# First hand-synchronised version of the whole layer: Mamba block with transposed scan read-out, then the FP4-quantised gated FFN

A Trainium2 kernel in raw Bass, reviewed for correctness before it was run.

## The reference

~~~python
import numpy as np
import jax
import jax.numpy as jnp
def _softmax(x, axis=-1):
    return jax.nn.softmax(x, axis=axis)
def _gelu(x):
    return jax.nn.gelu(x, approximate=True)
def _silu(x):
    return jax.nn.silu(x)
def _sigmoid(x):
    return jax.nn.sigmoid(x)
def _layernorm(x, axis=-1, eps=1e-05):
    m = jnp.mean(x, axis=axis, keepdims=True)
    v = jnp.var(x, axis=axis, keepdims=True)
    return (x - m) / jnp.sqrt(v + eps)
def _scatter_add(tgt, idx, src, axis=0):
    return tgt.at[idx].add(src)
def _segment_sum(src, seg, n):
    return jax.ops.segment_sum(src, seg, n)
kernel_name = 'mk_sandwich_d1_jaxref_r8_ddaade'
def setup_inputs(seed: int=0):
    np.random.seed(seed)
    _w = jnp.asarray
    def _L0_attn_setup():
        import jax, jax.numpy as jnp
        import numpy as np
        from jax import lax
        D_MODEL = 128
        D_STATE = 16
        D_CONV = 4
        EXPAND = 2
        D_INNER = EXPAND * D_MODEL
        DT_RANK = (D_MODEL + 15) // 16
        B, L = (2, 256)
        EPS = 1e-05
        def _layernorm(x, g, b):
            mu = jnp.mean(x, axis=-1, keepdims=True)
            var = jnp.mean(jnp.square(x - mu), axis=-1, keepdims=True)
            return (x - mu) * lax.rsqrt(var + EPS) * g + b
        def _causal_dwconv(u, w, b):
            din, dc = w.shape
            up = jnp.pad(u, ((0, 0), (dc - 1, 0), (0, 0)))
            k = w.T[:, None, :]
            out = lax.conv_general_dilated(up, k, (1,), 'VALID', dimension_numbers=('NWC', 'WIO', 'NWC'), feature_group_count=din)
            return out + b
        def _mamba(h, in_proj_w, conv_w, conv_b, x_proj_w, dt_w, dt_b, A_log, D, out_proj_w):
            xz = h @ in_proj_w
            u, z = jnp.split(xz, 2, axis=-1)
            u = jax.nn.silu(_causal_dwconv(u, conv_w, conv_b))
            x_dbl = u @ x_proj_w
            dt, Bm, Cm = jnp.split(x_dbl, [DT_RANK, DT_RANK + D_STATE], axis=-1)
            delta = jax.nn.softplus(dt @ dt_w + dt_b)
            A = -jnp.exp(A_log)
            dA = jnp.exp(jnp.einsum('bld,dn->bldn', delta, A))
            dBu = jnp.einsum('bld,bln,bld->bldn', delta, Bm, u)
            def step(hst, inp):
                dA_t, dBu_t, C_t = inp
                hst = dA_t * hst + dBu_t
                y = jnp.einsum('bdn,bn->bd', hst, C_t)
                return (hst, y)
            h0 = jnp.zeros((u.shape[0], D_INNER, D_STATE), u.dtype)
            _, ys = lax.scan(step, h0, (dA.transpose(1, 0, 2, 3), dBu.transpose(1, 0, 2, 3), Cm.transpose(1, 0, 2)))
            y = ys.transpose(1, 0, 2) + u * D
            y = y * jax.nn.silu(z)
            return y @ out_proj_w
        key = jax.random.key(seed)
        ks = jax.random.split(key, 12)
        s = 0.02
        inp = {'x': jax.random.normal(ks[0], (B, L, D_MODEL), jnp.float32), 'ln_g': jnp.ones((D_MODEL,), jnp.float32), 'ln_b': jnp.zeros((D_MODEL,), jnp.float32), 'sq_w': jax.random.normal(ks[1], (D_MODEL, D_MODEL), jnp.float32) * s, 'sq_b': jnp.zeros((D_MODEL,), jnp.float32), 'srw_w': jax.random.normal(ks[2], (D_MODEL, D_MODEL), jnp.float32) * s, 'srw_b': jnp.zeros((D_MODEL,), jnp.float32), 'res_scale': jnp.ones((1,), jnp.float32), 'in_proj_w': jax.random.normal(ks[3], (D_MODEL, 2 * D_INNER), jnp.float32) * s, 'conv_w': jax.random.normal(ks[4], (D_INNER, D_CONV), jnp.float32) * 0.1, 'conv_b': jnp.zeros((D_INNER,), jnp.float32), 'x_proj_w': jax.random.normal(ks[5], (D_INNER, DT_RANK + 2 * D_STATE), jnp.float32) * s, 'dt_w': jax.random.normal(ks[6], (DT_RANK, D_INNER), jnp.float32) * s, 'dt_b': jnp.full((D_INNER,), -4.6, jnp.float32), 'A_log': jnp.log(jnp.broadcast_to(jnp.arange(1, D_STATE + 1, dtype=jnp.float32), (D_INNER, D_STATE))), 'D': jnp.ones((D_INNER,), jnp.float32), 'out_proj_w': jax.random.normal(ks[7], (D_INNER, D_MODEL), jnp.float32) * s}
        return inp
    _L0_attn_in = _L0_attn_setup()
    def _L0_ffn_setup():
        import jax, jax.numpy as jnp
        import numpy as np
        BLOCK = 16
        _GRID = jnp.array([0.0, 0.5, 1.0, 1.5, 2.0, 3.0, 4.0, 6.0], dtype=jnp.float32)
        _MID = jnp.array([0.25, 0.75, 1.25, 1.75, 2.5, 3.5, 5.0], dtype=jnp.float32)
        def fp4_quant_dequant(x):
            shape = x.shape
            xb = x.reshape(shape[:-1] + (shape[-1] // BLOCK, BLOCK))
            scale = jnp.max(jnp.abs(xb), axis=-1, keepdims=True) / 6.0
            scale = jnp.maximum(scale, jnp.float32(1e-12))
            xn = xb / scale
            idx = jnp.searchsorted(_MID, jnp.abs(xn))
            q = _GRID[idx] * jnp.sign(xn) * scale
            return q.reshape(shape)
        def fp4_linear(x, w):
            xq = fp4_quant_dequant(x)
            wq = fp4_quant_dequant(w)
            return jnp.einsum('bsk,nk->bsn', xq, wq)
        key = jax.random.key(seed)
        k1, k2, k3, k4 = jax.random.split(key, 4)
        H, I = (128, 352)
        x = jax.random.normal(k1, (4, 512, H), dtype=jnp.float32)
        w_gate = jax.random.normal(k2, (I, H), dtype=jnp.float32) * 0.02
        w_up = jax.random.normal(k3, (I, H), dtype=jnp.float32) * 0.02
        w_down = jax.random.normal(k4, (H, I), dtype=jnp.float32) * 0.02
        return {'x': x, 'w_gate': w_gate, 'w_up': w_up, 'w_down': w_down}
    _L0_ffn_in = _L0_ffn_setup()
    _d = {'L0_attn_x': _L0_attn_in['x'], 'L0_attn_ln_g': _L0_attn_in['ln_g'], 'L0_attn_ln_b': _L0_attn_in['ln_b'], 'L0_attn_sq_w': _L0_attn_in['sq_w'], 'L0_attn_sq_b': _L0_attn_in['sq_b'], 'L0_attn_srw_w': _L0_attn_in['srw_w'], 'L0_attn_srw_b': _L0_attn_in['srw_b'], 'L0_attn_res_scale': _L0_attn_in['res_scale'], 'L0_attn_in_proj_w': _L0_attn_in['in_proj_w'], 'L0_attn_conv_w': _L0_attn_in['conv_w'], 'L0_attn_conv_b': _L0_attn_in['conv_b'], 'L0_attn_x_proj_w': _L0_attn_in['x_proj_w'], 'L0_attn_dt_w': _L0_attn_in['dt_w'], 'L0_attn_dt_b': _L0_attn_in['dt_b'], 'L0_attn_A_log': _L0_attn_in['A_log'], 'L0_attn_D': _L0_attn_in['D'], 'L0_attn_out_proj_w': _L0_attn_in['out_proj_w'], 'L0_ffn_w_gate': _L0_ffn_in['w_gate'], 'L0_ffn_w_up': _L0_ffn_in['w_up'], 'L0_ffn_w_down': _L0_ffn_in['w_down']}
    _x0 = _d['L0_attn_x']
    _d['L0_attn_x'] = jax.random.normal(jax.random.fold_in(jax.random.key(seed), 1), (4, 512, 128), dtype=_x0.dtype)
    del _x0
    return _d
def reference(L0_attn_x, L0_attn_ln_g, L0_attn_ln_b, L0_attn_sq_w, L0_attn_sq_b, L0_attn_srw_w, L0_attn_srw_b, L0_attn_res_scale, L0_attn_in_proj_w, L0_attn_conv_w, L0_attn_conv_b, L0_attn_x_proj_w, L0_attn_dt_w, L0_attn_dt_b, L0_attn_A_log, L0_attn_D, L0_attn_out_proj_w, L0_ffn_w_gate, L0_ffn_w_up, L0_ffn_w_down):
    def _L0_attn_ref(x, ln_g, ln_b, sq_w, sq_b, srw_w, srw_b, res_scale, in_proj_w, conv_w, conv_b, x_proj_w, dt_w, dt_b, A_log, D, out_proj_w):
        import jax, jax.numpy as jnp
        import numpy as np
        from jax import lax
        D_MODEL = 128
        D_STATE = 16
        D_CONV = 4
        EXPAND = 2
        D_INNER = EXPAND * D_MODEL
        DT_RANK = (D_MODEL + 15) // 16
        B, L = (2, 256)
        EPS = 1e-05
        def _layernorm(x, g, b):
            mu = jnp.mean(x, axis=-1, keepdims=True)
            var = jnp.mean(jnp.square(x - mu), axis=-1, keepdims=True)
            return (x - mu) * lax.rsqrt(var + EPS) * g + b
        def _causal_dwconv(u, w, b):
            din, dc = w.shape
            up = jnp.pad(u, ((0, 0), (dc - 1, 0), (0, 0)))
            k = w.T[:, None, :]
            out = lax.conv_general_dilated(up, k, (1,), 'VALID', dimension_numbers=('NWC', 'WIO', 'NWC'), feature_group_count=din)
            return out + b
        def _mamba(h, in_proj_w, conv_w, conv_b, x_proj_w, dt_w, dt_b, A_log, D, out_proj_w):
            xz = h @ in_proj_w
            u, z = jnp.split(xz, 2, axis=-1)
            u = jax.nn.silu(_causal_dwconv(u, conv_w, conv_b))
            x_dbl = u @ x_proj_w
            dt, Bm, Cm = jnp.split(x_dbl, [DT_RANK, DT_RANK + D_STATE], axis=-1)
            delta = jax.nn.softplus(dt @ dt_w + dt_b)
            A = -jnp.exp(A_log)
            dA = jnp.exp(jnp.einsum('bld,dn->bldn', delta, A))
            dBu = jnp.einsum('bld,bln,bld->bldn', delta, Bm, u)
            def step(hst, inp):
                dA_t, dBu_t, C_t = inp
                hst = dA_t * hst + dBu_t
                y = jnp.einsum('bdn,bn->bd', hst, C_t)
                return (hst, y)
            h0 = jnp.zeros((u.shape[0], D_INNER, D_STATE), u.dtype)
            _, ys = lax.scan(step, h0, (dA.transpose(1, 0, 2, 3), dBu.transpose(1, 0, 2, 3), Cm.transpose(1, 0, 2)))
            y = ys.transpose(1, 0, 2) + u * D
            y = y * jax.nn.silu(z)
            return y @ out_proj_w
        residual = x
        h = _layernorm(x, ln_g, ln_b)
        h = h + (h @ sq_w + sq_b)
        y = _mamba(h, in_proj_w, conv_w, conv_b, x_proj_w, dt_w, dt_b, A_log, D, out_proj_w)
        y = y * (y @ srw_w + srw_b)
        return residual + res_scale * y
    def _L0_ffn_ref(x, w_gate, w_up, w_down):
        import jax, jax.numpy as jnp
        import numpy as np
        BLOCK = 16
        _GRID = jnp.array([0.0, 0.5, 1.0, 1.5, 2.0, 3.0, 4.0, 6.0], dtype=jnp.float32)
        _MID = jnp.array([0.25, 0.75, 1.25, 1.75, 2.5, 3.5, 5.0], dtype=jnp.float32)
        def fp4_quant_dequant(x):
            shape = x.shape
            xb = x.reshape(shape[:-1] + (shape[-1] // BLOCK, BLOCK))
            scale = jnp.max(jnp.abs(xb), axis=-1, keepdims=True) / 6.0
            scale = jnp.maximum(scale, jnp.float32(1e-12))
            xn = xb / scale
            idx = jnp.searchsorted(_MID, jnp.abs(xn))
            q = _GRID[idx] * jnp.sign(xn) * scale
            return q.reshape(shape)
        def fp4_linear(x, w):
            xq = fp4_quant_dequant(x)
            wq = fp4_quant_dequant(w)
            return jnp.einsum('bsk,nk->bsn', xq, wq)
        gate = fp4_linear(x, w_gate)
        y = fp4_linear(x, w_up)
        h = jax.nn.silu(gate) * y
        return fp4_linear(h, w_down)
    x = L0_attn_x
    x = x + _layernorm(_L0_attn_ref(_layernorm(x, axis=-1), L0_attn_ln_g, L0_attn_ln_b, L0_attn_sq_w, L0_attn_sq_b, L0_attn_srw_w, L0_attn_srw_b, L0_attn_res_scale, L0_attn_in_proj_w, L0_attn_conv_w, L0_attn_conv_b, L0_attn_x_proj_w, L0_attn_dt_w, L0_attn_dt_b, L0_attn_A_log, L0_attn_D, L0_attn_out_proj_w), axis=-1)
    x = x + _layernorm(_L0_ffn_ref(_layernorm(x, axis=-1), L0_ffn_w_gate, L0_ffn_w_up, L0_ffn_w_down), axis=-1)
    return x
_drawn_inputs = setup_inputs
def setup_inputs(seed=0):
    import zlib
    import numpy as np
    out = dict(_drawn_inputs(seed))
    spreads = {'L0_attn_ln_g': (1.0, 0.6),
     'L0_attn_ln_b': (0.0, 0.8),
     'L0_attn_sq_b': (0.0, 0.8),
     'L0_attn_srw_b': (0.0, 0.8),
     'L0_attn_conv_b': (0.0, 0.8),
     'L0_attn_dt_b': (-4.599999904632568, 0.6),
     'L0_attn_D': (1.0, 0.6)}
    factors = {'L0_attn_sq_w': 8.0,
     'L0_attn_srw_w': 8.0,
     'L0_attn_in_proj_w': 8.0,
     'L0_attn_conv_w': 8.0,
     'L0_attn_x_proj_w': 8.0,
     'L0_attn_dt_w': 8.0,
     'L0_attn_A_log': 8.0,
     'L0_attn_out_proj_w': 8.0}
    for name, (base, spread) in spreads.items():
        noise = np.random.default_rng([zlib.crc32(name.encode()), seed]).standard_normal(out[name].shape)
        drawn = base * np.exp(spread * noise) if base else spread * noise
        out[name] = jnp.asarray(drawn.astype(out[name].dtype))
    for name, factor in factors.items():
        out[name] = (out[name] * factor).astype(out[name].dtype)
    return out
~~~

## The kernel

A first version; none has passed the check yet.

The kernel computes both halves of the layer on one core, with explicit semaphores between the five engines and sequences handled in groups of two. The causal convolution is folded into the input projection as four shifted matmuls. The selective scan runs one state at a time on the Vector engine; its result is transposed, weighted by C per time step, transposed back and summed over the states in PSUM. FP4 rounding adds and subtracts a magnitude-dependent constant, and one SBUF arena and the eight PSUM banks are reused from phase to phase.

~~~python
import concourse.bass as bass
from concourse import mybir
from contextlib import ExitStack
def mamba_fp4_sandwich_kernel(nc, x_d, ln_g, ln_b, sq_w, sq_b, srw_w, srw_b, res_scale, in_proj_w, conv_w,
                              conv_b, x_proj_w, dt_w, dt_b, A_log, D_skip, out_proj_w, w_gate, w_up, w_down,
                              out_d):
    fp32 = mybir.dt.float32
    i32 = mybir.dt.int32
    ALU = mybir.AluOpType
    ACT = mybir.ActivationFunctionType
    AX = mybir.AxisListType
    B, L, DM = x_d.shape
    P = 128
    DI = in_proj_w.shape[1] // 2
    DT = DI // P
    NS = A_log.shape[1]
    TAPS = conv_w.shape[1]
    R = dt_w.shape[0]
    C = L // P
    F = w_gate.shape[0]
    FT = [(i, min(P, F - i)) for i in range(0, F, P)]
    NF = len(FT)
    BLK = 16
    LB = DM // BLK * C
    HB = F // BLK * C
    WW = 2 * NF * DM + F
    WB = WW // BLK
    EPS = 1e-5
    MAGIC = float(2 ** 22)
    FLOOR = 1.5 * MAGIC
    NUDGE = 1.0 + 2.0 ** -22
    G = 2
    ctx = ExitStack()
    with ctx:
        ctx.enter_context(nc.allow_non_contiguous_dma(reason="parameter vectors as columns"))
        def sb(name, shape, dt=fp32):
            return ctx.enter_context(nc.sbuf_tensor(name, shape, dt))
        def sem(name):
            return ctx.enter_context(nc.semaphore(name))
        bank = [ctx.enter_context(nc.psum_tensor(f"bank{i}", [P, 512], fp32)) for i in range(8)]
        lng = sb("lng", [P, 1])
        lnb = sb("lnb", [P, 1])
        sqb = sb("sqb", [P, 1])
        srwb = sb("srwb", [P, 1])
        rsc = sb("rsc", [P, 1])
        convb = sb("convb", [P, DT])
        convbh = sb("convbh", [P, DT])
        dtb = sb("dtb", [P, DT])
        dsk = sb("dsk", [P, DT])
        negA = sb("negA", [P, DT, NS])
        sqw = sb("sqw", [P, DM])
        srww = sb("srww", [P, DM])
        inw = sb("inw", [P, 2 * DI])
        convw = sb("convw", [P, DI, TAPS])
        tapw = sb("tapw", [P, TAPS, DI])
        xpw = sb("xpw", [P, DT, R + 2 * NS])
        dtw = sb("dtw", [R, DI])
        outw = sb("outw", [P, DT, DM])
        wraw = sb("wraw", [P, WW])
        wM = sb("wM", [P, WW])
        wt = sb("wt", [P, WW])
        wguT = sb("wguT", [P, 2, F])
        wdT = sb("wdT", [P, NF, DM])
        ident = sb("ident", [P, P])
        minus_half = sb("minus_half", [P, C])
        xs = sb("xs", [P, B * C, DM])
        h0 = sb("h0", [P, B * C, DM])
        hn = sb("hn", [P, B * C, DM])
        u = sb("u", [P, B, DT, L])
        zs = sb("zs", [P, B, DT, L])
        delta = sb("delta", [P, B, DT, L])
        du = sb("du", [P, B, DT, L])
        Ct = sb("Ct", [P, B, C, NS])
        dtB = sb("dtB", [R + NS, B, L])
        stats = sb("stats", [P, C, 6])
        mv = sb("mv", [P, B, C, 2])
        ve = sb("ve", [P, B, C])
        rstd = sb("rstd", [P, B, C])
        BR = 4
        Bbc = sb("Bbc", [P, 2, BR, L])
        scratch = nc.dram_tensor("b_rows", (B, NS, L), fp32, kind="Internal").ap()
        arena = sb("arena", [P, 14 * 1024])
        at = [0]
        def take(shape, restart=False):
            if restart:
                at[0] = 0
            n = 1
            for s in shape:
                n *= s
            v = arena[:, at[0]:at[0] + n]
            at[0] += n
            names = "abc"[:len(shape)]
            spec = " ".join(names)
            return v.rearrange(f"p ({spec}) -> p {spec}", **dict(zip(names[1:], shape[1:])))
        th = take([G, DT, L], True)
        half = take([G, DT, L])
        xb = take([G, DT, L])
        ex = take([G, DT, L])
        lg = take([G, DT, L])
        dd = take([G, DT, L])
        h1T = take([G, L])
        hT = take([G, L])
        dB = take([3, DT, L], True)
        hs = take([3, DT, L])
        hc = take([2, C, DI])
        y2T, y3T, hfM, hft = (delta[:, i] for i in range(4))
        hfT = take([G, L], True)
        gth = take([G, F])
        hh = take([G, C * F])
        hM = take([G, C * F])
        ht = take([G, C * F])
        hqT = take([NF, L])
        amax = sb("amax", [P, HB])
        recip = sb("recip", [P, HB])
        nsc_hf = sb("nsc_hf", [P, G, LB])
        nsc_hh = sb("nsc_hh", [P, G, HB])
        nsc_w = sb("nsc_w", [P, WB])
        x_in = [sem(f"x_in{b}") for b in range(B)]
        b_out = [sem(f"b_out{b}") for b in range(B)]
        b_in = [sem(f"b_in{i}") for i in range(2)]
        names = ("par_in w_in out_done const_ready link_v link_g tap_ready a_ready "
                 "mv1 rs1 mv2 rs2 hn_ready hnT_ready h1T_ready sq_ready hT_ready conv_ready ug_ready u_ready "
                 "z_ready zg_ready zs_ready xp_ready dtB_ready cp_ready C_ready dp_ready xb_ready ax_ready "
                 "ex_ready lg_ready dd_ready lc_ready delta_ready du_ready "
                 "dA_ready dB_ready scan_done hT2_ready hc_ready hc_used y_read "
                 "yg_ready op_ready y2T_ready sr_ready y3T_ready y3_ready y3_read mv3 rs3 ln3_ready x1_ready mv4 "
                 "rs4 hx_ready hfM_ready hfq_ready hfqd_ready hfqT_ready hfT_ready g_ready th_ready g_read "
                 "up_ready up_read hx2_ready hM_ready hq_ready hqd_ready hqT_ready hqT_read down_ready mv5 rs5 "
                 "ln5_ready o_ready wx_ready wM_ready wq_ready wqd_ready wT_ready wT_read a_exp")
        S = {n: sem(n) for n in names.split()}
        block = ctx.enter_context(nc.Block())
        NPAR = 16
        dAb = [bank[2], bank[3], bank[6], bank[7]]
        def flat(v):
            return v.rearrange("p a b -> p (a b)")
        groups = [range(g, g + G) for g in range(0, B, G)]
        x_v = x_d.rearrange("b (c p) d -> p b c d", p=P)
        out_v = out_d.rearrange("b (c p) d -> p b c d", p=P)
        xs_v = xs[:, :, :].rearrange("p (b c) d -> p b c d", c=C)
        h0_v = h0[:, :, :].rearrange("p (b c) d -> p b c d", c=C)
        hn_v = hn[:, :, :].rearrange("p (b c) d -> p b c d", c=C)
        @block.sync
        def _(sp):
            for b in range(B):
                sp.dma_start(xs_v[:, b], x_v[:, b]).then_inc(x_in[b], 16)
            for s, w in enumerate((w_gate, w_up)):
                for i, (f, m) in enumerate(FT):
                    sp.dma_start(wraw[0:m, (s * NF + i) * DM:(s * NF + i + 1) * DM],
                                 w[f:f + m, :]).then_inc(S["w_in"], 16)
            sp.dma_start(wraw[:, 2 * NF * DM:], w_down).then_inc(S["w_in"], 16)
            for b in range(B):
                sp.wait_ge(S["dtB_ready"], b + 1)
                sp.dma_start(scratch[b], dtB[R:R + NS, b, :]).then_inc(b_out[b], 16)
            for b in range(B):
                sp.wait_ge(b_out[b], 16)
                for q in range(NS // BR):
                    load = b * NS // BR + q
                    if load >= 2:
                        sp.wait_ge(S["dB_ready"], BR * (load - 1))
                    sp.dma_start(Bbc[:, load % 2],
                                 scratch[b, q * BR:(q + 1) * BR, :].unsqueeze(0).broadcast_to([P, BR, L])
                                 ).then_inc(b_in[load % 2], 16)
            for b in range(B):
                sp.wait_ge(S["o_ready"], b + 1)
                sp.dma_start(out_v[:, b], hn_v[:, b]).then_inc(S["out_done"], 16)
            sp.wait_ge(S["out_done"], 16 * B)
        @block.gpsimd
        def _(pool):
            n = [0]
            def link(ins):
                n[0] += 1
                ins.then_inc(S["link_g"], 1)
                pool.wait_ge(S["link_g"], n[0])
            link(nc.gpsimd.memset(ident[:, :], 0.0))
            nc.gpsimd.memset(minus_half[:, :], -0.5)
            f, m = FT[-1]
            for s in range(2):
                o = (s * NF + NF - 1) * DM
                nc.gpsimd.memset(wraw[m:P, o:o + DM], 0.0)
            nc.gpsimd.affine_select(out=ident[:, :], in_=ident[:, :], compare_op=ALU.not_equal, fill=1.0, base=0,
                                    pattern=[[-1, P]], channel_multiplier=1).then_inc(S["const_ready"], 1)
            def rsqrt(k, b):
                pool.wait_ge(S[f"mv{k}"], b + 1)
                nc.gpsimd.tensor_tensor(rstd[:, b, :], ve[:, b, :], minus_half[:, :], ALU.pow).then_inc(S[f"rs{k}"], 1)
            pool.wait_ge(S["const_ready"], 1)
            for g in groups:
                for b in g:
                    rsqrt(1, b)
                for b in g:
                    rsqrt(2, b)
                for b in g:
                    pool.wait_ge(S["dd_ready"], b + 1)
                    pool.wait_ge(S["lg_ready"], b + 1)
                    link(nc.gpsimd.tensor_tensor(dd[:, b % G], ex[:, b % G], dd[:, b % G], ALU.subtract))
                    nc.gpsimd.tensor_tensor(lg[:, b % G], lg[:, b % G], dd[:, b % G], ALU.add).then_inc(S["lc_ready"], 1)
                for b in g:
                    pool.wait_ge(S["delta_ready"], b + 1)
                    nc.gpsimd.tensor_tensor(du[:, b], delta[:, b], u[:, b], ALU.mult).then_inc(S["du_ready"], 1)
            pool.wait_ge(S["du_ready"], B)
            pool.wait_ge(S["wq_ready"], 1)
            v = wt[:, :].rearrange("p (k e) -> p k e", e=BLK)
            nc.gpsimd.tensor_tensor(v, v, nsc_w[:, :].unsqueeze(2).broadcast_to([P, WB, BLK]),
                                    ALU.mult).then_inc(S["wqd_ready"], 1)
            for b in range(B):
                for s in range(NS):
                    k = b * NS + s
                    load = k // BR
                    if k % BR == 0:
                        pool.wait_ge(b_in[load % 2], 16 * (load // 2 + 1))
                    if k >= 3:
                        pool.wait_ge(S["scan_done"], DT * (k - 2))
                    row = Bbc[:, load % 2, s % BR, :].unsqueeze(1).broadcast_to([P, DT, L])
                    nc.gpsimd.tensor_tensor(dB[:, k % 3], du[:, b], row, ALU.mult).then_inc(S["dB_ready"], 1)
            for g in groups:
                for b in g:
                    rsqrt(3, b)
                for b in g:
                    pool.wait_ge(S["ln3_ready"], b + 1)
                    nc.gpsimd.tensor_tensor(xs_v[:, b], xs_v[:, b], hn_v[:, b],
                                            ALU.add).then_inc(S["x1_ready"], 1)
                for b in g:
                    rsqrt(4, b)
                for b in g:
                    pool.wait_ge(S["hfq_ready"], b + 1)
                    v = hft[:, b % G].rearrange("p (k e) -> p k e", e=BLK)
                    nc.gpsimd.tensor_tensor(v, v, nsc_hf[:, b % G].unsqueeze(2).broadcast_to([P, LB, BLK]),
                                            ALU.mult).then_inc(S["hfqd_ready"], 1)
                for b in g:
                    pool.wait_ge(S["hq_ready"], b + 1)
                    v = ht[:, b % G].rearrange("p (k e) -> p k e", e=BLK)
                    nc.gpsimd.tensor_tensor(v, v, nsc_hh[:, b % G].unsqueeze(2).broadcast_to([P, HB, BLK]),
                                            ALU.mult).then_inc(S["hqd_ready"], 1)
                for b in g:
                    rsqrt(5, b)
                for b in g:
                    pool.wait_ge(S["ln5_ready"], b + 1)
                    nc.gpsimd.tensor_tensor(hn_v[:, b], xs_v[:, b], hn_v[:, b],
                                            ALU.add).then_inc(S["o_ready"], 1)
        @block.scalar
        def _(act):
            def load(dst, src):
                act.dma_start(dst, src).then_inc(S["par_in"], 16)
            col = lambda v: v.rearrange("(p o) -> p o", o=1)
            cols = lambda v: v.rearrange("(k p) -> p k", p=P)
            load(lng[:, :], col(ln_g))
            load(lnb[:, :], col(ln_b))
            load(sqb[:, :], col(sq_b))
            load(sqw[:, :], sq_w)
            load(inw[:, :], in_proj_w)
            load(convw[:, :, :], conv_w.unsqueeze(0).broadcast_to([P, DI, TAPS]))
            load(convb[:, :], cols(conv_b))
            load(xpw[:, :, :], x_proj_w.rearrange("(k p) n -> p k n", p=P))
            load(dtw[:, :], dt_w)
            load(dtb[:, :], cols(dt_b))
            load(negA[:, :, :], A_log.rearrange("(k p) n -> p k n", p=P))
            load(dsk[:, :], cols(D_skip))
            load(outw[:, :, :], out_proj_w.rearrange("(k p) n -> p k n", p=P))
            load(srww[:, :], srw_w)
            load(srwb[:, :], col(srw_b))
            load(rsc[:, :], res_scale.unsqueeze(0).broadcast_to([P, 1]))
            act.wait_ge(S["par_in"], 16 * NPAR)
            nc.scalar.activation(negA[:, :, :], negA[:, :, :], ACT.Exp).then_inc(S["a_exp"], 1)
            act.wait_ge(S["a_ready"], 1)
            for g in groups:
                for b in g:
                    act.wait_ge(S["hnT_ready"], b + 1)
                    nc.scalar.activation(h1T[:, b % G], bank[b % G][:, :], ACT.Identity, bias=lnb[:, 0:1],
                                         scale=lng[:, 0:1]).then_inc(S["h1T_ready"], 1)
                for b in g:
                    for dt in range(DT):
                        act.wait_ge(S["conv_ready"], DT * b + dt + 1)
                        if b >= G:
                            act.wait_ge(S["zs_ready"], b - G + 1)
                        nc.scalar.activation(th[:, b % G, dt], bank[4 + dt][:, :], ACT.Tanh,
                                             bias=convbh[:, dt:dt + 1], scale=0.5)
                        nc.scalar.activation(half[:, b % G, dt], bank[4 + dt][:, :], ACT.Identity,
                                             bias=convbh[:, dt:dt + 1], scale=0.5).then_inc(S["ug_ready"], 1)
                for b in g:
                    for dt in range(DT):
                        act.wait_ge(S["z_ready"], DT * b + dt + 1)
                        act.wait_ge(S["u_ready"], b + 1)
                        nc.scalar.activation(th[:, b % G, dt], bank[6 + dt][:, :], ACT.Tanh, scale=0.5)
                        nc.scalar.activation(half[:, b % G, dt], bank[6 + dt][:, :], ACT.Copy,
                                             scale=0.5).then_inc(S["zg_ready"], 1)
                for b in g:
                    act.wait_ge(S["xp_ready"], b + 1)
                    nc.scalar.activation(dtB[:, b, :], bank[b % G][0:R + NS, :], ACT.Copy).then_inc(S["dtB_ready"], 1)
                    act.wait_ge(S["cp_ready"], b + 1)
                    nc.scalar.activation(Ct[:, b].rearrange("p c n -> p (c n)"), bank[2 + b % G][:, 0:C * NS],
                                         ACT.Copy).then_inc(S["C_ready"], 1)
                for b in g:
                    for dt in range(DT):
                        act.wait_ge(S["dp_ready"], DT * b + dt + 1)
                        if b >= G:
                            act.wait_ge(S["delta_ready"], b - G + 1)
                        nc.scalar.activation(xb[:, b % G, dt], bank[4 + dt][:, :], ACT.Identity,
                                             bias=dtb[:, dt:dt + 1]).then_inc(S["xb_ready"], 1)
                for b in g:
                    act.wait_ge(S["ax_ready"], b + 1)
                    if b >= G:
                        act.wait_ge(S["lc_ready"], b - G + 1)
                    nc.scalar.activation(ex[:, b % G], dd[:, b % G], ACT.Exp, scale=-1.0).then_inc(S["ex_ready"], 1)
                for b in g:
                    act.wait_ge(S["ex_ready"], b + 1)
                    if b >= G:
                        act.wait_ge(S["delta_ready"], b - G + 1)
                    nc.scalar.activation(lg[:, b % G], ex[:, b % G], ACT.Ln, bias=1.0).then_inc(S["lg_ready"], 1)
            act.wait_ge(S["wx_ready"], 1)
            nc.scalar.activation(wM[:, :], wraw[:, :], ACT.Abs, scale=MAGIC).then_inc(S["wM_ready"], 1)
            for s in range(2):
                act.wait_ge(S["wT_ready"], s + 1)
                nc.scalar.activation(wguT[:, s, :], bank[s][:, 0:F], ACT.Copy).then_inc(S["wT_read"], 1)
            act.wait_ge(S["wT_ready"], 3)
            for i, (f, m) in enumerate(FT):
                nc.scalar.activation(wdT[0:m, i, :], bank[2][0:m, i * DM:(i + 1) * DM],
                                     ACT.Copy).then_inc(S["wT_read"], 1)
            act.wait_ge(S["delta_ready"], B)
            def decay(b, s, dt):
                m = (b * NS + s) * DT + dt
                if m >= 4:
                    act.wait_ge(S["scan_done"], m - 3)
                nc.scalar.activation(dAb[m % 4][:, :], delta[:, b, dt], ACT.Exp,
                                     scale=negA[:, dt, s:s + 1]).then_inc(S["dA_ready"], 1)
            def weigh(b, s, p):
                k = b * NS + s
                act.wait_ge(S["hT2_ready"], 2 * k + p + 1)
                if k >= 2:
                    act.wait_ge(S["hc_used"], k - 1)
                for c in (2 * p, 2 * p + 1):
                    last = nc.scalar.activation(hc[:, k % 2, c], bank[4 + p][:, (c % 2) * DI:(c % 2 + 1) * DI],
                                                ACT.Copy, scale=Ct[:, b, c, s:s + 1])
                last.then_inc(S["hc_ready"], 1)
            for b in range(B):
                for s in range(NS):
                    for dt in range(DT):
                        decay(b, s, dt)
                        if s > 0:
                            weigh(b, s - 1, dt)
                for p in range(2):
                    weigh(b, NS - 1, p)
            for g in groups:
                for b in g:
                    act.wait_ge(S["op_ready"], b + 1)
                    if b >= G:
                        act.wait_ge(S["y3T_ready"], b - G + 1)
                    nc.scalar.activation(y2T[:, b % G], bank[b % G][:, :], ACT.Copy).then_inc(S["y2T_ready"], 1)
                for b in g:
                    act.wait_ge(S["hx_ready"], b + 1)
                    if b >= G:
                        act.wait_ge(S["hfq_ready"], b - G + 1)
                    nc.scalar.activation(hfM[:, b % G], flat(hn_v[:, b]), ACT.Abs,
                                         scale=MAGIC).then_inc(S["hfM_ready"], 1)
                for b in g:
                    act.wait_ge(S["hfqT_ready"], b + 1)
                    if b >= G:
                        act.wait_ge(S["up_ready"], C * (b - G + 1))
                    nc.scalar.activation(hfT[:, b % G], bank[6 + b % G][:, :], ACT.Copy).then_inc(S["hfT_ready"], 1)
                for b in g:
                    for c in range(C):
                        ci = b * C + c
                        act.wait_ge(S["g_ready"], ci + 1)
                        if ci >= 2:
                            act.wait_ge(S["g_read"], ci - 1)
                        nc.scalar.activation(gth[:, ci % 2], bank[ci % 2][:, 0:F], ACT.Tanh,
                                             scale=0.5).then_inc(S["th_ready"], 1)
                for b in g:
                    act.wait_ge(S["hx2_ready"], b + 1)
                    if b >= G:
                        act.wait_ge(S["hq_ready"], b - G + 1)
                    nc.scalar.activation(hM[:, b % G], hh[:, b % G], ACT.Abs, scale=MAGIC).then_inc(S["hM_ready"], 1)
                for b in g:
                    for i, (f, m) in enumerate(FT):
                        act.wait_ge(S["hqT_ready"], NF * b + i + 1)
                        if b > 0:
                            act.wait_ge(S["down_ready"], b)
                        nc.scalar.activation(hqT[0:m, i], bank[4 + i][0:m, :], ACT.Copy).then_inc(S["hqT_read"], 1)
        @block.tensor
        def _(pe):
            def transposed(out, src, start=True, stop=True):
                m = src.shape[0]
                return nc.tensor.matmul(out, src, ident[0:m, 0:m], start=start, stop=stop, is_transpose=True)
            pe.wait_ge(S["const_ready"], 1)
            pe.wait_ge(S["par_in"], 16 * NPAR)
            for g in groups:
                g0, g1 = g[0], g[-1] + 1
                for b in g:
                    pe.wait_ge(S["hn_ready"], b + 1)
                    if b >= G:
                        pe.wait_ge(S["dtB_ready"], b - G + 1)
                    for c in range(C):
                        last = transposed(bank[b % G][:, c * P:(c + 1) * P], hn_v[:, b, c])
                    last.then_inc(S["hnT_ready"], 1)
                for b in g:
                    pe.wait_ge(S["h1T_ready"], b + 1)
                    if b >= G:
                        pe.wait_ge(S["C_ready"], b - G + 1)
                    nc.tensor.matmul(bank[2 + b % G][:, :], sqw[:, :], h1T[:, b % G], start=True,
                                     stop=True).then_inc(S["sq_ready"], 1)
                if g0 == 0:
                    pe.wait_ge(S["tap_ready"], 1)
                for b in g:
                    pe.wait_ge(S["hT_ready"], b + 1)
                    for dt in range(DT):
                        if b > g0:
                            pe.wait_ge(S["ug_ready"], DT * (b - 1) + dt + 1)
                        elif b > 0:
                            pe.wait_ge(S["xb_ready"], DT * (b - 1) + dt + 1)
                        for lag in range(TAPS):
                            last = nc.tensor.matmul(bank[4 + dt][:, lag:L], tapw[:, TAPS - 1 - lag, dt * P:(dt + 1) * P],
                                                    hT[:, b % G, 0:L - lag], start=(lag == 0), stop=(lag == TAPS - 1))
                        last.then_inc(S["conv_ready"], 1)
                for b in g:
                    for dt in range(DT):
                        if b > 0:
                            pe.wait_ge(S["zg_ready"], DT * (b - 1) + dt + 1)
                        nc.tensor.matmul(bank[6 + dt][:, :], inw[:, DI + dt * P:DI + (dt + 1) * P], hT[:, b % G],
                                         start=True, stop=True).then_inc(S["z_ready"], 1)
                for b in g:
                    pe.wait_ge(S["u_ready"], b + 1)
                    for dt in range(DT):
                        last = nc.tensor.matmul(bank[b % G][0:R + NS, :], xpw[:, dt, 0:R + NS], u[:, b, dt],
                                                start=(dt == 0), stop=(dt == DT - 1))
                    last.then_inc(S["xp_ready"], 1)
                    for c in range(C):
                        for dt in range(DT):
                            last = nc.tensor.matmul(bank[2 + b % G][:, c * NS:(c + 1) * NS],
                                                    u[:, b, dt, c * P:(c + 1) * P], xpw[:, dt, R + NS:],
                                                    start=(dt == 0), stop=(dt == DT - 1))
                    last.then_inc(S["cp_ready"], 1)
                for b in g:
                    pe.wait_ge(S["dtB_ready"], b + 1)
                    for dt in range(DT):
                        if b > g0:
                            pe.wait_ge(S["xb_ready"], DT * (b - 1) + dt + 1)
                        else:
                            pe.wait_ge(S["ug_ready"], DT * (g1 - 1) + dt + 1)
                        nc.tensor.matmul(bank[4 + dt][:, :], dtw[:, dt * P:(dt + 1) * P], dtB[0:R, b, :],
                                         start=True, stop=True).then_inc(S["dp_ready"], 1)
            pe.wait_ge(S["wqd_ready"], 1)
            pe.wait_ge(S["dtB_ready"], B)
            for s in range(2):
                for i, (f, m) in enumerate(FT):
                    last = transposed(bank[s][:, f:f + m], wt[0:m, (s * NF + i) * DM:(s * NF + i + 1) * DM])
                last.then_inc(S["wT_ready"], 1)
            pe.wait_ge(S["C_ready"], B)
            for i, (f, m) in enumerate(FT):
                last = transposed(bank[2][0:m, i * DM:(i + 1) * DM], wt[:, 2 * NF * DM + f:2 * NF * DM + f + m])
            last.then_inc(S["wT_ready"], 1)
            pe.wait_ge(S["wT_read"], 2 + NF)
            def turn(b, s, p):
                k = b * NS + s
                pe.wait_ge(S["scan_done"], DT * (k + 1))
                if k >= 1:
                    pe.wait_ge(S["hc_ready"], 2 * (k - 1) + p + 1)
                for c in (2 * p, 2 * p + 1):
                    for dt in range(DT):
                        o = (c % 2) * DI + dt * P
                        last = transposed(bank[4 + p][:, o:o + P], hs[:, k % 3, dt, c * P:(c + 1) * P])
                last.then_inc(S["hT2_ready"], 1)
            def gather(b, s, p):
                k = b * NS + s
                pe.wait_ge(S["hc_ready"], 2 * k + p + 1)
                if s == 0 and b > 0:
                    pe.wait_ge(S["y_read"], b)
                for c in (2 * p, 2 * p + 1):
                    for dt in range(DT):
                        last = transposed(bank[dt][:, c * P:(c + 1) * P], hc[:, k % 2, c, dt * P:(dt + 1) * P],
                                          start=(s == 0 and c == 0), stop=(s == NS - 1))
                if p == 1:
                    last.then_inc(S["hc_used"], 1)
            for b in range(B):
                for s in range(NS):
                    for p in range(2):
                        turn(b, s, p)
                        if s > 0:
                            gather(b, s - 1, p)
                for p in range(2):
                    gather(b, NS - 1, p)
            pe.wait_ge(S["y_read"], B)
            for g in groups:
                g0, g1 = g[0], g[-1] + 1
                pe.wait_ge(S["g_read"], C * g0)
                for b in g:
                    pe.wait_ge(S["yg_ready"], b + 1)
                    for dt in range(DT):
                        last = nc.tensor.matmul(bank[b % G][:, :], outw[:, dt], u[:, b, dt], start=(dt == 0),
                                                stop=(dt == DT - 1))
                    last.then_inc(S["op_ready"], 1)
                pe.wait_ge(S["up_read"], C * g0)
                for b in g:
                    pe.wait_ge(S["y2T_ready"], b + 1)
                    nc.tensor.matmul(bank[2 + b % G][:, :], srww[:, :], y2T[:, b % G], start=True,
                                     stop=True).then_inc(S["sr_ready"], 1)
                pe.wait_ge(S["hqT_read"], NF * g0)
                for b in g:
                    pe.wait_ge(S["y3T_ready"], b + 1)
                    for c in range(C):
                        last = transposed(bank[4 + b % G][:, c * P:(c + 1) * P], y3T[:, b % G, c * P:(c + 1) * P])
                    last.then_inc(S["y3_ready"], 1)
                pe.wait_ge(S["ln5_ready"], g0)
                for b in g:
                    pe.wait_ge(S["hfqd_ready"], b + 1)
                    for c in range(C):
                        last = transposed(bank[6 + b % G][:, c * P:(c + 1) * P], hft[:, b % G, c * P:(c + 1) * P])
                    last.then_inc(S["hfqT_ready"], 1)
                for b in g:
                    pe.wait_ge(S["hfT_ready"], b + 1)
                    for c in range(C):
                        ci = b * C + c
                        rows = hfT[:, b % G, c * P:(c + 1) * P]
                        if ci >= g0 * C + 2:
                            pe.wait_ge(S["g_read"], ci - 1)
                        nc.tensor.matmul(bank[ci % 2][:, 0:F], rows, wguT[:, 0, :], start=True,
                                         stop=True).then_inc(S["g_ready"], 1)
                        if ci >= g0 * C + 2:
                            pe.wait_ge(S["up_read"], ci - 1)
                        nc.tensor.matmul(bank[2 + ci % 2][:, 0:F], rows, wguT[:, 1, :], start=True,
                                         stop=True).then_inc(S["up_ready"], 1)
                for b in g:
                    pe.wait_ge(S["hqd_ready"], b + 1)
                    for i, (f, m) in enumerate(FT):
                        if b > g0:
                            pe.wait_ge(S["hqT_read"], NF * (b - 1) + i + 1)
                        for c in range(C):
                            last = transposed(bank[4 + i][0:m, c * P:(c + 1) * P], ht[:, b % G, c * F + f:c * F + f + m])
                        last.then_inc(S["hqT_ready"], 1)
                    pe.wait_ge(S["hqT_read"], NF * (b + 1))
                    pe.wait_ge(S["ln5_ready"], b)
                    for c in range(C):
                        for i, (f, m) in enumerate(FT):
                            last = nc.tensor.matmul(bank[7][:, c * P:(c + 1) * P], hqT[0:m, i, c * P:(c + 1) * P],
                                                    wdT[0:m, i, :], start=(i == 0), stop=(i == NF - 1))
                    last.then_inc(S["down_ready"], 1)
        @block.vector
        def _(dve):
            n = [0]
            def link(ins):
                n[0] += 1
                ins.then_inc(S["link_v"], 1)
                dve.wait_ge(S["link_v"], n[0])
            def moments(k, b, rows):
                for c in range(C):
                    last = nc.vector.bn_stats(stats[:, c, :], rows(c))
                link(last)
                for c in range(C):
                    last = nc.vector.bn_aggr(mv[:, b, c, :], stats[:, c, :])
                link(last)
                nc.vector.tensor_scalar(ve[:, b, :], mv[:, b, :, 1], EPS, None, ALU.add).then_inc(S[f"mv{k}"], 1)
            def normed(k, b, rows, out):
                dve.wait_ge(S[f"rs{k}"], b + 1)
                for c in range(C):
                    last = nc.vector.tensor_scalar(out[:, c], rows(c), mv[:, b, c, 0:1], rstd[:, b, c:c + 1],
                                                   ALU.subtract, ALU.mult)
                return last
            def scales(v, blocks, neg_scale, unit):
                vb = v.rearrange("p (k e) -> p k e", e=BLK)
                am, rc = amax[:, 0:blocks], recip[:, 0:blocks]
                link(nc.vector.tensor_reduce(am, vb, AX.X, ALU.max, apply_absolute_value=True))
                nc.vector.tensor_scalar(rc, am, NUDGE / 6.0, 1e-12 * unit * NUDGE, ALU.mult, ALU.max)
                link(nc.vector.tensor_scalar(neg_scale, am, -1.0 / (6.0 * unit), -1e-12, ALU.mult, ALU.min))
                link(nc.vector.reciprocal(rc, rc))
                return nc.vector.tensor_tensor(vb, vb, rc.unsqueeze(2).broadcast_to([P, blocks, BLK]), ALU.mult)
            def rounded(v, magic, t):
                link(nc.vector.scalar_tensor_tensor(t, magic, FLOOR, v, ALU.max, ALU.add))
                return nc.vector.scalar_tensor_tensor(t, magic, FLOOR, t, ALU.max, ALU.subtract)
            dve.wait_ge(S["par_in"], 16 * NPAR)
            for k in range(TAPS):
                last = nc.vector.tensor_tensor(tapw[:, k, :], inw[:, 0:DI], convw[:, :, k], ALU.mult)
            last.then_inc(S["tap_ready"], 1)
            nc.vector.tensor_scalar(convbh[:, :], convb[:, :], 0.5, None, ALU.mult)
            dve.wait_ge(S["a_exp"], 1)
            nc.vector.tensor_scalar(negA[:, :, :], negA[:, :, :], -1.0, None, ALU.mult).then_inc(S["a_ready"], 1)
            for g in groups:
                for b in g:
                    dve.wait_ge(x_in[b], 16)
                    moments(1, b, lambda c: xs_v[:, b, c])
                for b in g:
                    link(normed(1, b, lambda c: xs_v[:, b, c], h0_v[:, b]))
                    moments(2, b, lambda c: h0_v[:, b, c])
                for b in g:
                    normed(2, b, lambda c: h0_v[:, b, c], hn_v[:, b]).then_inc(S["hn_ready"], 1)
                for b in g:
                    dve.wait_ge(S["sq_ready"], b + 1)
                    if b >= G:
                        dve.wait_ge(S["z_ready"], DT * (b - G + 1))
                    nc.vector.scalar_tensor_tensor(hT[:, b % G], bank[2 + b % G][:, :], sqb[:, 0:1], h1T[:, b % G],
                                                   ALU.add, ALU.add).then_inc(S["hT_ready"], 1)
                for b in g:
                    dve.wait_ge(S["ug_ready"], DT * (b + 1))
                    nc.vector.scalar_tensor_tensor(flat(u[:, b]), flat(th[:, b % G]), 1.0, flat(half[:, b % G]),
                                                   ALU.add, ALU.mult).then_inc(S["u_ready"], 1)
                for b in g:
                    dve.wait_ge(S["zg_ready"], DT * (b + 1))
                    nc.vector.scalar_tensor_tensor(flat(zs[:, b]), flat(th[:, b % G]), 1.0, flat(half[:, b % G]),
                                                   ALU.add, ALU.mult).then_inc(S["zs_ready"], 1)
                for b in g:
                    dve.wait_ge(S["xb_ready"], DT * (b + 1))
                    if b >= G:
                        dve.wait_ge(S["lc_ready"], b - G + 1)
                    nc.vector.tensor_scalar(flat(dd[:, b % G]).bitcast(i32), flat(xb[:, b % G]).bitcast(i32),
                                            0x7FFFFFFF, None, ALU.bitwise_and).then_inc(S["ax_ready"], 1)
                for b in g:
                    dve.wait_ge(S["ex_ready"], b + 1)
                    nc.vector.tensor_scalar(dd[:, b % G], ex[:, b % G], 1.0, -1.0, ALU.add,
                                            ALU.add).then_inc(S["dd_ready"], 1)
                for b in g:
                    dve.wait_ge(S["lc_ready"], b + 1)
                    nc.vector.scalar_tensor_tensor(flat(delta[:, b]), flat(xb[:, b % G]), 0.0, flat(lg[:, b % G]),
                                                   ALU.max, ALU.add).then_inc(S["delta_ready"], 1)
            dve.wait_ge(S["w_in"], 16 * (2 * NF + 1))
            dve.wait_ge(S["const_ready"], 1)
            scales(wraw[:, :], WB, nsc_w[:, :], 1.0).then_inc(S["wx_ready"], 1)
            dve.wait_ge(S["wM_ready"], 1)
            rounded(wraw[:, :], wM[:, :], wt[:, :]).then_inc(S["wq_ready"], 1)
            for b in range(B):
                for s in range(NS):
                    k = b * NS + s
                    for dt in range(DT):
                        dve.wait_ge(S["dA_ready"], DT * k + dt + 1)
                        if dt == 0:
                            dve.wait_ge(S["dB_ready"], k + 1)
                            if k >= 3:
                                dve.wait_ge(S["hT2_ready"], 2 * (k - 2))
                        nc.vector.tensor_tensor_scan(hs[:, k % 3, dt], dAb[(DT * k + dt) % 4][:, :], dB[:, k % 3, dt],
                                                     0.0, ALU.mult, ALU.add).then_inc(S["scan_done"], 1)
                dve.wait_ge(S["hc_used"], NS * (b + 1))
                for dt in range(DT):
                    last = nc.vector.scalar_tensor_tensor(u[:, b, dt], u[:, b, dt], dsk[:, dt:dt + 1], bank[dt][:, :],
                                                          ALU.mult, ALU.add)
                last.then_inc(S["y_read"], 1)
                dve.wait_ge(S["y_read"], b + 1)
                nc.vector.tensor_tensor(flat(u[:, b]), flat(u[:, b]), flat(zs[:, b]), ALU.mult).then_inc(S["yg_ready"], 1)
            for g in groups:
                for b in g:
                    dve.wait_ge(S["sr_ready"], b + 1)
                    if b >= G:
                        dve.wait_ge(S["y3_ready"], b - G + 1)
                    nc.vector.scalar_tensor_tensor(y3T[:, b % G], bank[2 + b % G][:, :], srwb[:, 0:1], y2T[:, b % G],
                                                   ALU.add, ALU.mult).then_inc(S["y3T_ready"], 1)
                for b in g:
                    dve.wait_ge(S["y3_ready"], b + 1)
                    link(nc.vector.scalar_tensor_tensor(flat(hn_v[:, b]), bank[4 + b % G][:, :], rsc[:, 0:1],
                                                        flat(h0_v[:, b]), ALU.mult, ALU.add))
                    moments(3, b, lambda c: hn_v[:, b, c])
                for b in g:
                    normed(3, b, lambda c: hn_v[:, b, c], hn_v[:, b]).then_inc(S["ln3_ready"], 1)
                for b in g:
                    dve.wait_ge(S["x1_ready"], b + 1)
                    moments(4, b, lambda c: xs_v[:, b, c])
                for b in g:
                    link(normed(4, b, lambda c: xs_v[:, b, c], hn_v[:, b]))
                    scales(flat(hn_v[:, b]), LB, nsc_hf[:, b % G], 1.0).then_inc(S["hx_ready"], 1)
                for b in g:
                    dve.wait_ge(S["hfM_ready"], b + 1)
                    if b >= G:
                        dve.wait_ge(S["hfqT_ready"], b - G + 1)
                    rounded(flat(hn_v[:, b]), hfM[:, b % G], hft[:, b % G]).then_inc(S["hfq_ready"], 1)
                for b in g:
                    for c in range(C):
                        ci = b * C + c
                        hv = hh[:, b % G, c * F:(c + 1) * F]
                        dve.wait_ge(S["th_ready"], ci + 1)
                        nc.vector.scalar_tensor_tensor(hv, gth[:, ci % 2], 1.0, bank[ci % 2][:, 0:F], ALU.add,
                                                       ALU.mult).then_inc(S["g_read"], 1)
                        dve.wait_ge(S["g_read"], ci + 1)
                        dve.wait_ge(S["up_ready"], ci + 1)
                        nc.vector.tensor_tensor(hv, hv, bank[2 + ci % 2][:, 0:F], ALU.mult).then_inc(S["up_read"], 1)
                    dve.wait_ge(S["up_read"], C * (b + 1))
                    scales(hh[:, b % G], HB, nsc_hh[:, b % G], 2.0).then_inc(S["hx2_ready"], 1)
                for b in g:
                    dve.wait_ge(S["hM_ready"], b + 1)
                    if b >= G:
                        dve.wait_ge(S["hqT_ready"], NF * (b - G + 1))
                    rounded(hh[:, b % G], hM[:, b % G], ht[:, b % G]).then_inc(S["hq_ready"], 1)
                for b in g:
                    dve.wait_ge(S["down_ready"], b + 1)
                    moments(5, b, lambda c: bank[7][:, c * P:(c + 1) * P])
                    normed(5, b, lambda c: bank[7][:, c * P:(c + 1) * P], hn_v[:, b]).then_inc(S["ln5_ready"], 1)
_INS = ["x", "ln_g", "ln_b", "sq_w", "sq_b", "srw_w", "srw_b", "res_scale", "in_proj_w", "conv_w", "conv_b",
        "x_proj_w", "dt_w", "dt_b", "A_log", "D", "out_proj_w"]
_FFN = ["w_gate", "w_up", "w_down"]
def kernel(**inputs):
    import numpy as _np
    import concourse.bacc as _bacc
    from concourse import mybir as _mybir
    from concourse.bass_utils import run_bass_kernel_spmd as _run
    nc = _bacc.Bacc("TRN2", target_bir_lowering=False, num_devices=1)
    arrays, args = {}, []
    for name in [f"L0_attn_{n}" for n in _INS] + [f"L0_ffn_{n}" for n in _FFN]:
        a = _np.ascontiguousarray(inputs[name])
        arrays[f"in_{name}"] = a
        args.append(nc.dram_tensor(f"in_{name}", a.shape, _mybir.dt.from_np(a.dtype), kind="ExternalInput").ap())
    shape = inputs["L0_attn_x"].shape
    out = nc.dram_tensor("out", shape, _mybir.dt.float32, kind="ExternalOutput").ap()
    mamba_fp4_sandwich_kernel(nc, *args, out)
    return _run(nc, [arrays], core_ids=[0]).results[0]["out"]
~~~

## The check

The check is the build for the chip, then a run in the instruction-level simulator with its race detector on. The run must end, and the outputs must be finite and agree with the reference within bounds. The ways it can end:

A. it passes
B. a data race: two accesses to the same memory (SBUF, PSUM or DRAM) that nothing orders, a PSUM bank conflict among them
C. a semaphore race: a wait that different increments can meet, or an increment or clear that is not ordered with a wait and can change what the wait sees
D. deadlock or hang: instructions wait on each other for ever, whether the build finds the cycle, the simulator stops, or the run times out
E. NaN or inf turns up in an output or on the way
F. wrong values: finite, but they differ from the reference by more than the check allows
G. a read of memory that was never written or still holds another tile's data, or an access out of bounds
H. the build refuses the kernel: no space, an operand or instruction that the hardware rules do not allow, or a check of the builder such as low-precision accumulation
I. the chip stops the program with an error

## The review, before the run

Sizes: B=4, L=512, DT=2, NS=16, C=4, F=352, NF=3, WW=1120, G=2.

**Space.** SBUF comes to about 203 KiB per partition, under the roughly 208 KiB usable. The first arena layout fills exactly 14·1024 words, the later ones 8192 and 11712. PSUM is eight full banks, and fewer than 100 semaphores are used.

**Scan loop, k = 16b+s.**
- `dB[k % 3]` is rewritten after `scan_done >= DT*(k-2)`, so scan k−3 is over.
- `dAb[m % 4]` is rewritten after `scan_done >= m-3`, so scan m−4 is over.
- `hs[k % 3]` is rewritten after `hT2_ready >= 2*(k-2)`, which is both turns of k−3.
- `bank[4+p]` is rewritten after `hc_ready >= 2*(k-1)+p+1`.
- `hc[k % 2]` is rewritten after `hc_used >= k-1`.
- `Bbc` load n waits for `BR*(n-1)` products, so load n−2 is consumed. `b_in` has one semaphore per slot.
- At a sequence boundary, `gather(b, 0)` waits for `y_read >= b`, and DVE reads only after `hc_used >= 16(b+1)`.
- PE's order (turn k, gather k−1) and ACT's order (decay k, weigh k−1) only wait backwards. No cycle found.

**Phase 1 buffers.** `th` and `half` wait on `zs_ready` and `u_ready`. `xb` and `lg` wait on `delta_ready`; `ex` and `dd` wait on `lc_ready`. `h1T` has no direct wait for its old readers. `hnT_ready` for b=2 follows PE's earlier `sq` and, through `hn_ready`, DVE's `hT`, so it is ordered.

**PSUM reuse.** Conv and dt share banks 4 and 5 through `ug_ready` and `xb_ready`. Weight transposes wait for `dtB_ready >= B` and `C_ready >= B`, and PE then waits for `wT_read` 2+3=5, matching five ACT copies. In the FFN, `g_read`, `up_read`, `hqT_read` and `ln5_ready` guard banks 0–1, 2–3, 4–6 and 7. `y3_read` is never used, but PE reaches banks 4 and 5 again only through `hqd_ready`, which follows DVE's read.

**Arena and `delta` aliases.** Phase 2 starts after `delta_ready` or `du_ready` reaches B. Phase 3 starts after `y_read >= B`, which implies every scan, decay and gather is finished.

**Same-engine read after write.** DVE and Pool chains use `link` or a wait on their own semaphore. ACT reads its own `Ct` behind `wT_ready >= 3`, which PE raises after `C_ready >= B`.

**DMA counts.** There are 16 parameter loads against `NPAR = 16`, and seven weight loads against `16*(2*NF+1)`. The scratch read waits for `b_out[b]`.

**Uninitialised reads.** Rows 96–127 of the last gate and up chunks are zeroed by Pool before `const_ready`. Other partial tiles are sliced with `0:m`.

**Numerics.** Below 1.5 the constant is 1.5·2^22, with ulp 0.5; above that it is |v|·2^22, giving steps 0.5, 1 and 2 at the FP4 grid's boundaries. `magic - t` yields −round(v), and the negative scale restores the sign. `NUDGE` pushes ties down, as `searchsorted` does. `hh` holds 2h and `unit=2.0` corrects the scale. Softplus carries a log1p correction, which matters because `dt_b` can make delta tiny while A reaches 16^8. Decays underflow to 0 and stay finite. A few FP4 flips at midpoints remain possible.

**Least trusted.** `gather` accumulates fp32 transposes over 16 states with `start=(s == 0 and c == 0)`. The first write clears the bank's bits, columns c=1..3 then overwrite, and later states add. The Trainium skill's PSUM page denies accumulation only to transposes of 1- or 2-byte elements and saw fp32 ones set the bits, so this should hold. If an fp32 transpose did not add, y would keep only the last state.

Other legality doubts are Pool `ALU.pow`, the integer immediate `0x7FFFFFFF` in `bitwise_and`, and `ACT.Copy` with a per-partition scale. None contradicts a stated rule.

Chances: A 0.64, B 0.06, C 0.02, D 0.03, E 0.02, F 0.10, G 0.02, H 0.10, I 0.01.
Forecast: A.

## The result

The version failed with a data race.

~~~text
RaceCondition: Serialization hazard (Pool instruction with Q7 core 6 writing SBUF partitions 96-111 then Pool instruction with Q7 core 0 writing SBUF partitions 96-111): the earlier instruction is Pool instruction #6 and engine Pool is only synchronized with Pool instructions through #5 when the current instruction issues; two Q7 cores both reading, or both writing, the same 16 SBUF partitions at the same time can corrupt data and hang the Pool engine (seen on trn2 hardware). Make the Pool engine wait for the earlier instruction's completion before it issues the current one.
Earlier instruction:
I-118 :  PL Memset wait:S[link_g]>=1 out=[dt.float32@minus_half_set:[[4, 128], [1, 4]]] mode=Const constant=3204448256 
Current instruction:
I-119 :  PL Memset out=[dt.float32@wraw_set+107776:[[1120, 32], [1, 128]]] mode=Const constant=0 
~~~

## The repair

A later version passed the same check. Against the failing version:

~~~diff
--- before.py
+++ after.py
@@ -172,11 +172,11 @@
                 ins.then_inc(S["link_g"], 1)
                 pool.wait_ge(S["link_g"], n[0])
             link(nc.gpsimd.memset(ident[:, :], 0.0))
-            nc.gpsimd.memset(minus_half[:, :], -0.5)
+            link(nc.gpsimd.memset(minus_half[:, :], -0.5))
             f, m = FT[-1]
             for s in range(2):
                 o = (s * NF + NF - 1) * DM
-                nc.gpsimd.memset(wraw[m:P, o:o + DM], 0.0)
+                link(nc.gpsimd.memset(wraw[m:P, o:o + DM], 0.0))
             nc.gpsimd.affine_select(out=ident[:, :], in_=ident[:, :], compare_op=ALU.not_equal, fill=1.0, base=0,
                                     pattern=[[-1, P]], channel_multiplier=1).then_inc(S["const_ready"], 1)
             def rsqrt(k, b):
@@ -314,6 +314,7 @@
             for i, (f, m) in enumerate(FT):
                 nc.scalar.activation(wdT[0:m, i, :], bank[2][0:m, i * DM:(i + 1) * DM],
                                      ACT.Copy).then_inc(S["wT_read"], 1)
+            act.wait_ge(S["wT_read"], 2 + NF)
             act.wait_ge(S["delta_ready"], B)
             def decay(b, s, dt):
                 m = (b * NS + s) * DT + dt
@@ -465,7 +466,7 @@
                 for c in (2 * p, 2 * p + 1):
                     for dt in range(DT):
                         last = transposed(bank[dt][:, c * P:(c + 1) * P], hc[:, k % 2, c, dt * P:(dt + 1) * P],
-                                          start=(s == 0 and c == 0), stop=(s == NS - 1))
+                                          start=(s == 0 and c == 0), stop=(s == NS - 1 and c == C - 1))
                 if p == 1:
                     last.then_inc(S["hc_used"], 1)
             for b in range(B):
~~~

## Which parts matter

Each of these was run through the same check:

- the repair without its part at lines 317 to 317 (from `act.wait_ge(S["delta_ready"], B)`) of the failing version: failed with a data race ("RaceCondition: Single-core race (core 0) / WRITE(bank2) without proper synchronization with prior op READ(bank2) which is Activation instruction #81, but this WRITE is only synchronized with Activation instructions through #78. / Prior Instruction I-524 : ACT Activation wait:S[wT_ready]>=3 out=[dt.float32@wdT_set:[[384, 128], [1, 128]]] in=[dt.float32@bank2_set:[[512, 128], [1, 128]], 0, 1, 0] func=ActivationFunctionType.Copy  update:S[wT_read]++1")
- only the part of the repair at lines 175 to 175 (from `nc.gpsimd.memset(minus_half[:, :], -0.5)`) of the failing version: failed with a data race, as before
- only the part of the repair at lines 179 to 179 (from `nc.gpsimd.memset(wraw[m:P, o:o + DM], 0.0)`) of the failing version: failed with a data race, as before
- only the part of the repair at lines 317 to 317 (from `act.wait_ge(S["delta_ready"], B)`) of the failing version: failed with a data race, as before
- only the part of the repair at lines 468 to 468 (from `start=(s == 0 and c == 0), stop=(s == NS - 1))`) of the failing version: failed with a data race, as before
- the repair without its part at lines 175 to 175 (from `nc.gpsimd.memset(minus_half[:, :], -0.5)`) of the failing version: failed with a data race, as before

## Why

The race is at the start of the Pool block:

`link(nc.gpsimd.memset(ident[:, :], 0.0))`
`nc.gpsimd.memset(minus_half[:, :], -0.5)`
`nc.gpsimd.memset(wraw[m:P, o:o + DM], 0.0)`

Only the first memset is linked. The tool shows that link as `wait:S[link_g]>=1` on I-118, the `minus_half` memset. Pool is therefore synchronised through #5, and #6 is still open when I-119 issues.

I-119 is the trip s=0. With F=352 the last chunk has f=256 and m=96, so o=2·128=256. The start is 96·1120+256=107776, as printed, over 32 partitions.

No byte is shared, since `minus_half` and `wraw` are different tensors. What is shared is a 16-partition group. In the 128-partition memset core 6 writes partitions 96-111. In the 32-partition memset starting at 96, the message gives those partitions to core 0. Two cores may then write the same group at once.

The other end of the sequence has the same shape. The s=1 memset covers partitions 96 to 127, and the `affine_select` over all 128 partitions follows with no wait. Every other Pool instruction in the block covers all 128 partitions, so this pairing occurs only here.

**The repair at 175 and 179.** `link(...)` increments `link_g` on completion and makes Pool wait for that count, which is what the message asks for. It is a cure, not a silencing. The part at 175 is needed: the repair without it still races. The part at 179 orders the s=1 memset before `affine_select`. The order it adds between the two `wraw` memsets, which cover the same partitions, seems incidental. The repair without 179 was not run. The run with 175 alone still races, but its message is not printed, and the ACT race below also remained in it. That 179 is needed is therefore inferred.

**The repair at 317.** This is a second, independent race, hidden behind the first. ACT copies the down-projection transposes out of bank 2 into `wdT`. Its next write to bank 2 is `decay(0, 0, 0)`, because `dAb[0]` is `bank[2]` and `if m >= 4` skips the wait for m=0. PE waits for `wT_read`, but ACT does not.

The printed numbers agree. Before `wM`, ACT issues 16 loads, one Exp and 30 activations in each of two groups, 77 in all. So `wM` is #78, the two `wguT` copies are #79 and #80, and the first `wdT` copy is #81. ACT knows #78 is complete because `wM_ready` leads through DVE, Pool and PE to `wT_ready`. Nothing tells it that #81 is. `act.wait_ge(S["wT_read"], 2 + NF)` counts all five copies and orders them. The repair without this line fails with the bank 2 message.

**The repair at 468.** It limits `stop` to the last chunk of the last state. Alone it leaves the race, as do 175, 179 and 317 alone. The repair without it was not run, so whether the pass needs it is open. It has nothing to do with the two races printed.

## On a chip

For the Pool race, yes on the tool's word: its message says that two Q7 cores writing the same 16 partitions at once can corrupt data and hang the Pool engine, seen on trn2 hardware; no chip run of this kernel is shown. For the bank 2 race nothing shown settles it: the Trainium skill's PSUM page calls the ScalarE queue strict FIFO, but does not say that a write cannot overtake an earlier read still in flight on the same engine.

## The review in hindsight

The review forecast a pass and gave B 0.06. The gap is in its paragraph on same-engine read after write: "DVE and Pool chains use `link` or a wait on their own semaphore." For such chains the sentence holds, but the code links one of the four opening memsets. The check looked no further than a read after a write of the same bytes, and did not ask whether Pool instructions on different tensors need an order.

The Trainium skill's page "GPSIMD Engine Reference" warns that consecutive Pool instructions are no barrier between the cores. It also gives core 6 partitions 96-111, so this exact clash between cores 6 and 0 could not be derived from the page alone. The one partial-partition Pool write, `wraw[m:P, ...]`, placed unlinked between two full-width instructions, was still the place to doubt. The review noted that write only as a cure for uninitialised rows.

The missing wait behind the second race could be read from the code. The review says "PE then waits for `wT_read` 2+3=5" and "`dAb[m % 4]` is rewritten after `scan_done >= m-3`". It stopped at PE and did not examine the rule's first trips. For m=0 the guard is skipped, and the next writer of bank 2 is ACT itself, with its own copies unconfirmed.

The named least-trusted place, the fp32 accumulation in `gather`, was not what failed. The repaired version passes with that accumulation kept.

## What to carry to other kernels

When a PSUM bank changes role between phases, list every last reader against the first writer, including a reader on the writer's own engine. A rotating-buffer guard such as `if m >= 4` says nothing about the first trips, whose predecessor belongs to the earlier phase.
